# A change to a kernel

A Trainium2 kernel in raw Bass. Each change is traced through the code before it is run; then its result is given, and at the end why.

## The inputs

The reference program's inputs, by name, type and shape:

~~~text
x: float32 [6250, 128]
src: int32 [100000]
dst: int32 [100000]
edge_attr_128: float32 [100000, 128]
edge_type_16: int32 [100000]
edge_type_4: int32 [100000]
edge_weight: float32 [100000]
L0_gnn_Wq1: float32 [128, 128]
L0_gnn_bq1: float32 [128]
L0_gnn_Wk1: float32 [128, 128]
L0_gnn_bk1: float32 [128]
L0_gnn_Wv1: float32 [128, 128]
L0_gnn_bv1: float32 [128]
L0_gnn_We1: float32 [1, 128]
L0_gnn_Ws1: float32 [128, 128]
L0_gnn_bs1: float32 [128]
L0_gnn_Wq2: float32 [128, 128]
L0_gnn_bq2: float32 [128]
L0_gnn_Wk2: float32 [128, 128]
L0_gnn_bk2: float32 [128]
L0_gnn_Wv2: float32 [128, 128]
L0_gnn_bv2: float32 [128]
L0_gnn_We2: float32 [1, 128]
L0_gnn_Ws2: float32 [128, 128]
L0_gnn_bs2: float32 [128]
L1_gnn_W1: float32 [256, 256]
L1_gnn_b1: float32 [256]
L1_gnn_W2: float32 [256, 128]
L1_gnn_b2: float32 [128]
L1_gnn_ln_gamma: float32 [128]
L1_gnn_ln_beta: float32 [128]
L2_gnn_edge_embeddings: float32 [16, 32]
L2_gnn_basis_s: float32 [8, 288]
L2_gnn_coef_s: float32 [16, 8]
L2_gnn_b_s: float32 [16]
L2_gnn_basis_r: float32 [8, 288]
L2_gnn_coef_r: float32 [16, 8]
L2_gnn_b_r: float32 [16]
L3_gnn_W1: float32 [4, 128, 128]
L3_gnn_root1: float32 [128, 128]
L3_gnn_b1: float32 [128]
L3_gnn_W2: float32 [4, 128, 128]
L3_gnn_root2: float32 [128, 128]
L3_gnn_b2: float32 [128]
~~~

## The kernel

This version passes the check below. Parts that the changes do not touch are left out, as marked.

~~~python
from contextlib import ExitStack
import concourse.bass as bass
import numpy as np
from concourse import mybir
F32, BF16, I32 = mybir.dt.float32, mybir.dt.bfloat16, mybir.dt.int32
ALU, ACT, AX = mybir.AluOpType, mybir.ActivationFunctionType, mybir.AxisListType
P = 128
N, E, D = 6250, 100000, 128
H, C = 4, 32
R16, R4, RD, NBASIS = 16, 4, 32, 8
NW = -(-N // P)
NPAD = NW * P
# ... lines 13 to 15 left out
SLOTS = 2 * STEPS
SB = -(-SLOTS // P)
SP = SB * P
CB = 20
CP = CB // 2
NCH = -(-SLOTS // CB)
NCH += NCH % 2
NPAIR = NCH // 2
assert NCH * CB <= SP and CB % 4 == 0
TC = -(-NTP // P)
RP = 56
RC = 8
LAPS = -(-NTP // RP)
TILES = 2 * RP * LAPS
# ... lines 30 to 36 left out
QW = H * KC
ACCW = D + 2 * H
# ... lines 39 to 46 left out
        self.sem, self.base = sem, base
    def at(self, n):
        return self.base + n
def gnn_program(nc, a, out):
    ctx = ExitStack()
    signals = {}
    used = {}
    def signal(name):
        if name not in signals:
            signals[name] = Signal(ctx.enter_context(nc.semaphore(name)), 1 if name in FROM_ONE else 0)
        return signals[name]
    def stage_end(**counts):
        for name, n in counts.items():
            signals[name].base += n
    def dram(name, shape, dt):
        return nc.dram_tensor(name, shape, dt).ap()
    def chain(engine, sig, base=0):
        count = [0]
        def link(ins):
            count[0] += 1
            ins.then_inc(sig.sem, 1)
            engine.wait_ge(sig.sem, sig.at(base + count[0]))
        link.count = count
        return link
    kv_table = dram("kv_table", (NPAD, KVW), F32)
    v_steps = dram("v_steps", (P, NCH * CB * D), F32)
    skip_rows = dram("skip_rows", (P, NW * D), F32)
# ... lines 74 to 79 stand in the diff
        def sb(stack, name, shape, dt=F32):
            used[name] = used.get(name, 0) + 1
            return stack.enter_context(nc.sbuf_tensor(f"{name}_{used[name]}", shape, dt))
        def pb(stack, name, shape, dt=F32):
            used[name] = used.get(name, 0) + 1
            return stack.enter_context(nc.psum_tensor(f"{name}_{used[name]}", shape, dt))
        x = sb(ctx, "x", [P, NW * D])
        ident = sb(ctx, "ident", [P, P])
        iota_row = sb(ctx, "iota_row", [P, P])
        iota_col = sb(ctx, "iota_col", [P, 1])
        ones = sb(ctx, "ones", [P, P])
        window_of = sb(ctx, "window_of", [1, SP // 2], I32)
        pair_of = sb(ctx, "pair_of", [1, SP // 2], I32)
# ... lines 93 to 110 stand in the diff
                ones_b = sb(done, "ones_b", [P, P], BF16)
                steps_row = sb(done, "steps_row", [P, SP])
# ... lines 113 to 115 left out
                last_i = sb(done, "last_i", [P, TC], I32)
                lastw_i = sb(done, "lastw_i", [P, TC], I32)
                last = sb(done, "last", [P, TC])
# ... lines 119 to 128 left out
                tmp = sb(done, "tmp", [P, SP])
                src_t = sb(done, "src_t", [P, SP])
# ... lines 131 to 136 stand in the diff
                ext = sb(done, "ext", [P, 2])
                ext2 = sb(done, "ext2", [2, 1])
                ext_d = sb(done, "ext_d", [2, 2])
                ext_b = sb(done, "ext_b", [P, 4])
                ps_row = pb(done, "ps_row", [P, 1024])
                ps_t = pb(done, "ps_t", [P, 512])
                ps_e = pb(done, "ps_e", [P, 2 * 1024])
                loaded, gathered, chained, counted, turned, copied, stored, ext_s = (
# ... lines 145 to 150 left out
                to_turn = [(dl, dloc_e), (ew_t, ew_e), (et16_t, et16_e), (src_t, src_i)]
                half = SP // 2
                LAYOUT_T = 150
                with nc.Block() as block:
                    @block.sync
                    def _(sp):
                        for name in FROM_ONE:
                            sp.sem_inc(signal(name).sem, 1)
                        loads = [(x[:, :], a["x"]), (ident[:, :], a["c_ident"]), (iota_row[:, :], a["c_iota_row"]),
# ... lines 160 to 164 left out
                        for to, of in loads:
# ... lines 166 to 172 stand in the diff
                        link(dve.memset(ones[:, :], 1.0))
                        link(dve.memset(ones_b[:, :], 1.0))
                        dve.wait_ge(loaded.sem, 16 * 12)
                        link(dve.scalar_tensor_tensor(src4_tiles[:, :], src_tiles[:, :], float(R4), et4_tiles[:, :],
# ... lines 177 to 261 left out
                    def _(act_e):
                        for n, (_, to) in enumerate(to_turn):
                            act_e.wait_ge(turned.sem, n + 2)
                            at = n % 2 * 1024
                            act_e.copy(to[:, :].rearrange("e (p b) -> e b p", b=SB),
                                       ps_e[:, at:at + SP].rearrange("e (b p) -> e b p", b=SB)).then_inc(copied.sem, 1)
                    @block.gpsimd
                    def _(pool):
                        pool.wait_ge(idx_ready.sem, 1)
                        for b in range(SB):
                            at = bass.IndirectOffsetOnAxis(ap=tile_t_i[:, b:b + 1], axis=0)
                            pool.indirect_dma_start(pk[:, b, :, :].rearrange("p f e -> p (f e)"), None,
                                                    a["int_rows"], at).then_inc(gathered.sem, 16)
                            pool.indirect_dma_start(blocked(ew_t)[:, b, :], None, a["ew_rows"], at)\
                                .then_inc(gathered.sem, 16)
        def project(src, w_all, cols, load, n_loads, stores, window, group, n_links, first=None,
                    act_window=None, keep=None):
# ... lines 279 to 335 left out
                    def _(pool):
                        with pool.Fori(0, NG) as g:
                            pool.wait_ge(turned.sem, turned.at(g))
                            pool.tensor_copy(xg[:, :], src[:, bass.ds(g * (G * D), G * D)]).then_inc(got.sem, 1)
# ... lines 340 to 398 left out
                w_all = sb(done, "w_all", [P, 4 * D])
# ... lines 400 to 417 left out
                def first(dve, link):
                    link(dve.memset(kv_out[:, :], 0.0))
# ... lines 420 to 439 left out
        def conv_scores(qsplit, alpha):
            done = ExitStack()
            with done:
# ... lines 443 to 462 left out
                GQ = CB // 4
                with nc.Block() as block:
# ... lines 465 to 480 left out
                    def _(sp):
                        with sp.Fori(0, NPAIR) as i:
                            for k in range(2):
                                sp.wait_ge(gathered[k].sem, gathered[k].at((i + 1) * (16 * CB)))
                                sp.dma_start(v_steps.rearrange("p (s c) -> p s c", c=D)[:, bass.ds((i * 2 + k) * CB, CB), :],
                                             kv4[:, k, :, 0:D]).then_inc(spilled[k].sem, 16)
                                sp.wait_ge(spilled[k].sem, spilled[k].at((i + 1) * 16))
                                sp.sem_inc(values_out[k].sem, 1)
# ... lines 489 to 501 left out
                    def _(pe):
                        with pe.Fori(0, NPAIR) as i:
                            for k in range(2):
# ... lines 505 to 508 left out
                                for q in range(GQ):
# ... lines 510 to 514 left out
                                    for s in range(4):
                                        for part in range(3):
                                            last_mm = pe.matmul(ps4[:, (k * GQ + q) % 2, s, 0:QW], st4[:, k, q * 4 + s, :],
                                                                q_of(ws[(q * 4 + s) // 2], part), start=(part == 0), stop=(part == 2))
                                    last_mm.then_inc(qe_made.sem, 1)
                    @block.vector
                    def _(dve):
                        dve.memset(alpha[:, NCH * CB * H:], 0.0)
                        with dve.Fori(0, NPAIR) as i:
                            for k in range(2):
                                dve.wait_ge(dl_in[k].sem, dl_in[k].at((i + 1) * 16))
                                dve.wait_ge(qe_used.sem, qe_used.at(2 * GQ * i))
                                dve.tensor_scalar(st4[:, k].rearrange("p s e -> p (s e)"), dl3[:, k, :], iota_col[:, :],
                                                  None, ALU.is_equal).then_inc(st_made[k].sem, 1)
# ... lines 529 to 536 left out
                                                  prod3.rearrange("p s (h c) -> p s h c", h=H),
                                                  AX.X, ALU.add).then_inc(summed[k].sem, 1)
# ... lines 539 to 545 stand in the diff
            with done:
                a_t = sb(done, "a_t", [P, heads * SP])
                f_t = sb(done, "f_t", [P, lanes * SP])
# ... lines 549 to 567 left out
                with nc.Block() as block:
                    @block.tensor
                    def _(pe):
                        for h in range(heads):
# ... lines 572 to 576 left out
                            last_mm.then_inc(turned_in.sem, 1)
                        for back in range(2):
                            pe.wait_ge(ready.sem, ready.at(2 * back + 1))
                            pe.transpose(ps_c[0:lanes, 0:P], ends[:, :], ident[:, :])
                            pe.transpose(ps_c[0:lanes, P:2 * P], totals[:, :], ident[:, :]).then_inc(turned.sem, 1)
# ... lines 582 to 678 left out
                    def _(act_e):
                        act_e.wait_ge(ready.sem, ready.at(5))
                        for h in range(heads):
                            act_e.activation(a3[:, h, :], a3[:, h, :], ACT.Exp).then_inc(weighed.sem, 1)
                        for h in range(heads):
                            act_e.wait_ge(out_turned.sem, out_turned.at(h + 1))
                            act_e.copy(s3.rearrange("e (p b) h -> e b p h", b=SB)[:, :, :, h],
                                       ps_a[:, h % 2 * 1024:h % 2 * 1024 + SP].rearrange("e (b p) -> e b p", b=SB))\
# ... lines 687 to 777 stand in the diff
            with done:
                vb = sb(done, "vb", [P, 2 * CB * D])
                pv = sb(done, "pv", [P, 2 * CB * ACCW])
# ... lines 781 to 783 left out
                pv4 = pv[:, :].rearrange("p (k s c) -> p k s c", k=2, s=CB)
# ... lines 785 to 787 left out
                fetched = signal("cs_fetched")
                def fill(block, read):
                    @block.sync
                    def _(sp):
                        with sp.Fori(0, NPAIR) as i:
                            for k in range(2):
# ... lines 794 to 796 left out
                                if with_edges:
                                    sp.wait_ge(read[k].sem, read[k].at(i * CP))
                                    _, ts = nc.values_load_multi_w_load_instructions(
                                        pair_of[0:1, bass.ds((i * 2 + k) * CP, CP)],
                                        engines=(mybir.EngineType.SP,), min_val=0, max_val=NTP)
                                    for m in range(CP):
# ... lines 803 to 813 stand in the diff
                            for k in range(2):
                                pool.wait_ge(read[k].sem, read[k].at(i * CP))
                                pool.wait_ge(v_in[k].sem, v_in[k].at((i + 1) * 16))
                                chunk = bass.ds((i * 2 + k) * CB, CB)
                                for h in range(H):
                                    pool.tensor_tensor(pv4[:, k, :, h * C:(h + 1) * C], vb4[:, k, :, h * C:(h + 1) * C],
                                                       w3[:, chunk, h:h + 1].to_broadcast([P, CB, C]), ALU.mult)\
                                        .then_inc(pv_made[k].sem, 1)
                                pool.tensor_copy(pv4[:, k, :, D:D + H], w3[:, chunk, :]).then_inc(pv_made[k].sem, 1)
                                pool.tensor_tensor(pv4[:, k, :, D + H:ACCW], w3[:, chunk, :],
# ... lines 824 to 830 stand in the diff
                if with_edges:
                    stage_end(cs_e_in0=16 * CP * NPAIR, cs_e_in1=16 * CP * NPAIR)
        def conv_finish(acc, total, y, layer, residual):
            done = ExitStack()
            with done:
# ... lines 836 to 838 left out
                loaded, chained, stored = signal("cf_loaded"), signal("cf_chain"), signal("cf_stored")
# ... lines 840 to 844 left out
                with nc.Block() as block:
                    @block.sync
                    def _(sp):
                        sp.dma_start(we_b[:, :], a[f"L0_gnn_We{layer}"][0, :].partition_broadcast(P)).then_inc(loaded.sem, 16)
                        if total > ACCW:
                            sp.dma_start(agg_rows.rearrange("p (w c) -> p w c", w=NW), acc3[:, :, ACCW:total])\
                              .then_inc(stored.sem, 16)
                            sp.wait_ge(stored.sem, stored.at(16))
                    @block.vector
                    def _(dve):
# ... lines 855 to 858 left out
                        dve.wait_ge(loaded.sem, loaded.at(16))
# ... lines 860 to 920 left out
                    def _(dve):
                        link = chain(dve, chained)
                        norm_steps(dve, link, scratch, y, x, centred, squared)
                        counts["chain"] = link.count[0]
                    @block.scalar
                    def _(act_e):
                        norm_squares(act_e, scratch, y, centred, squared)
                stage_end(ln_chain=counts["chain"], ln_centred=NG, ln_squared=2 * NG)
        def mlp_layer():
            done = ExitStack()
            with done:
# ... lines 932 to 951 left out
                GD = G * D
                HALF = GD // 2
                LINKS = 16
                by_window = lambda t: t[:, :].unsqueeze(1).to_broadcast([P, G, D])
                with nc.Block() as block:
# ... lines 957 to 970 left out
                    def _(pool):
                        pool.wait_ge(loaded.sem, 16 * 8)
                        with pool.Fori(0, NG) as g:
                            pool.wait_ge(turned.sem, turned.at(g * 2))
                            pool.wait_ge(based.sem, based.at(g))
                            pool.tensor_copy(xg[:, 0:GD], x[:, bass.ds(g * GD, GD)]).then_inc(got_x.sem, 1)
                            pool.wait_ge(got_x.sem, got_x.at(g + 1))
                            pool.wait_ge(normed.sem, normed.at(g))
                            pool.tensor_tensor(grouped(base), xg[:, 0:GD].rearrange("p (g c) -> p g c", g=G),
                                               by_window(beta_b), ALU.add).then_inc(based.sem, 1)
# ... lines 981 to 1008 left out
                    def _(pe):
# ... lines 1010 to 1019 left out
                        def products(g, more):
                            pe.wait_ge(xt_ready.sem, xt_ready.at(g * 2 + 2))
                            pe.wait_ge(silued.sem, silued.at(g * 4))
                            for n in range(4):
# ... lines 1024 to 1029 left out
                                last_mm.then_inc(hidden.sem, 1)
# ... lines 1031 to 1033 left out
                            pe.wait_ge(added.sem, added.at(g))
                            for w in range(G):
                                for j in range(2):
                                    last_mm = pe.matmul(ps_y[:, w * D:(w + 1) * D], ht[:, j * GD + w * D:j * GD + (w + 1) * D],
                                                        w2[:, j * D:(j + 1) * D], start=(j == 0), stop=(j == 1))
                            last_mm.then_inc(made.sem, 1)
                            if more:
                                turn(g + 1, 1)
                        pe.wait_ge(loaded.sem, 16 * 8)
# ... lines 1043 to 1048 left out
                    def _(dve):
                        dve.wait_ge(loaded.sem, 16 * 8)
                        with dve.Fori(0, NG) as g:
                            link = chain(dve, chained, g * LINKS)
                            dve.wait_ge(made.sem, made.at(g + 1))
                            dve.tensor_tensor(grouped(y), ps_y[:, 0:GD].rearrange("p (g c) -> p g c", g=G),
                                              by_window(b2_b), ALU.add).then_inc(added.sem, 1)
                            dve.wait_ge(added.sem, added.at(g + 1))
# ... lines 1057 to 1063 left out
                                       g * 2 + 2)
                            assert link.count[0] == LINKS
# ... lines 1066 to 1072 stand in the diff
                coef = sb(done, "coef", [NBASIS, 2 * R16])
                emb = sb(done, "emb", [RD, R16])
                bias_b = sb(done, "bias_b", [P, 2 * R16])
                prod = sb(done, "prod", [RD, 2 * R16])
                ps_w = pb(done, "ps_w", [P, 512])
                ps_r = pb(done, "ps_r", [P, 512])
                loaded, made, chained = signal("rw_loaded"), signal("rw_made"), signal("rw_chain")
                IN = 2 * D + RD
                with nc.Block() as block:
# ... lines 1082 to 1087 stand in the diff
                                      (bias_b[:, n * R16:(n + 1) * R16], a[f"L2_gnn_b_{k}"].partition_broadcast(P))]
                        for to, of in loads:
# ... lines 1090 to 1096 stand in the diff
                                at = (2 * n + m) * R16
                                pe.matmul(ps_w[:, at:at + R16], basis[:, n * IN + m * D:n * IN + (m + 1) * D], c,
                                          start=True, stop=True)
                            last_mm = pe.matmul(ps_r[0:RD, n * R16:(n + 1) * R16], basis[:, n * IN + 2 * D:(n + 1) * IN], c,
                                                start=True, stop=True)
                        last_mm.then_inc(made.sem, 1)
# ... lines 1103 to 1106 left out
                    def _(dve):
                        link = chain(dve, chained)
                        dve.wait_ge(made.sem, 1)
                        link(dve.tensor_copy(wrel[:, :], ps_w[:, 0:4 * R16]))
                        for n in range(2):
                            link(dve.tensor_tensor(prod[:, n * R16:(n + 1) * R16], ps_r[0:RD, n * R16:(n + 1) * R16],
                                                   emb[:, :], ALU.mult))
                        dve.wait_ge(made.sem, 2)
                        link(dve.tensor_tensor(rel_b[:, :], ps_w[:, 256:256 + 2 * R16], bias_b[:, :], ALU.add))
        def relation_project(wrel, rel_b, dsplit, xnm):
            done = ExitStack()
            with done:
# ... lines 1119 to 1124 left out
                def window(dve, y, j):
# ... lines 1126 to 1128 left out
                def group(dve, g, link):
# ... lines 1130 to 1133 left out
                                            parts[:, :].rearrange("p (k g c) -> p g k c", k=3, g=G))
                def stores(g, lo, hi):
# ... lines 1136 to 1142 stand in the diff
                ROUNDS = TILES // (2 * CT)
                TB = 112
                assert TILES % (2 * CT) == 0 and TILES % TB == 0 and TILES // TB * P <= 1024
                idx = sb(done, "idx", [P, 2 * CT], I32)
# ... lines 1147 to 1154 left out
                idx_ready, de_made, chained, turned, copied, stored, back = (signal(n) for n in (
# ... lines 1156 to 1165 left out
                with nc.Block() as block:
                    @block.gpsimd
                    def _(pool):
# ... lines 1169 to 1179 left out
                        pool.wait_ge(stored.sem, 16)
# ... lines 1181 to 1186 left out
                    def _(sp):
                        with sp.Fori(0, NPAIR) as i:
                            for k in range(2):
                                sp.wait_ge(st_made[k].sem, st_made[k].at(i))
                                sp.dma_start(dl3[:, k, :], dloc_slots[0, bass.ds((i * 2 + k) * (CB * P), CB * P)]
                                             .partition_broadcast(P)).then_inc(dl_in[k].sem, 16)
                        sp.wait_ge(copied.sem, 1)
                        sp.dma_start(src_score_rows.rearrange("(b t) e -> t b e", t=TB),
                                     src_rows[:, :].rearrange("t (b e) -> t b e", e=P)).then_inc(stored.sem, 16)
                    @block.scalar
                    def _(act_e):
                        with act_e.Fori(0, ROUNDS) as i:
                            for k in range(2):
                                act_e.wait_ge(gathered[k].sem, gathered[k].at((i + 1) * (16 * CT)))
                                act_e.copy(src_scores[:, bass.ds((i * 2 + k) * CT, CT)], from_src[:, k * CT:(k + 1) * CT])\
                                    .then_inc(kept[k].sem, 1)
                        act_e.wait_ge(turned.sem, 1)
                        act_e.copy(src_rows[:, :], ps_r[0:TB, 0:TILES // TB * P]).then_inc(copied.sem, 1)
# ... lines 1205 to 1244 left out
        def relation_sums(acc, weight, typed):
            done = ExitStack()
            with done:
# ... lines 1248 to 1262 left out
                with nc.Block() as block:
# ... lines 1264 to 1295 left out
                    def _(dve):
# ... lines 1297 to 1313 left out
                        dve.tensor_copy(acc[:, :], ps_a[:, 0:NW * R16]).then_inc(done_all.sem, 1)
                        dve.wait_ge(done_all.sem, done_all.at(1))
        def relation_finish(acc, rel_b, xnm):
            done = ExitStack()
            with done:
# ... lines 1319 to 1327 left out
                with nc.Block() as block:
# ... lines 1329 to 1356 left out
                    def _(act_e):
                        act_e.wait_ge(exp_needed.sem, 1)
# ... lines 1359 to 1365 stand in the diff
                b_b = sb(done, "b_b", [P, D])
                y_out = sb(done, "y_out", [P, G * R4 * D])
                root = sb(done, "root", [P, G * D])
                def load(sp, sig):
# ... lines 1370 to 1375 stand in the diff
                def act_window(act_e, y, j):
                    return act_e.copy(grouped(y_out)[:, j, :], y[:, 0:R4 * D])
                def group(dve, g, link):
                    link(dve.tensor_copy(grouped_at(acc, g), grouped(root)))
# ... lines 1380 to 1388 stand in the diff
                rows_in = sb(done, "rows_in", [P, 2 * RP * D])
                idx_ready, issuing, pairs_in, stepped = (signal(n) for n in ("rg_idx", "issuing", "rg_pairs_in", "rg_stepped"))
# ... lines 1391 to 1393 left out
                def fill(block, read):
                    @block.gpsimd
                    def _(pool):
                        def once_round(i, again):
                            for c in range(RP // RC):
                                pair = i * RP + c * RC
                                if again:
                                    pool.wait_ge(stepped.sem, stepped.at(pair))
# ... lines 1402 to 1414 left out
                    def _(sp):
                        with sp.Fori(0, LAPS) as i:
                            for c in range(RP // RC):
                                sp.wait_ge(gathered[c].sem, gathered[c].at((i + 1) * (16 * 2 * RC)))
                                sp.sem_inc(pairs_in.sem, RC)
# ... lines 1420 to 1424 left out
        def on_vector(emit):
            sig = signal("ov_chain")
# ... lines 1427 to 1429 left out
                def _(dve):
                    link = chain(dve, sig)
                    emit(dve, link)
                    counts["n"] = link.count[0]
# ... lines 1434 to 1436 left out
        for layer in (1, 2):
            total = ACCW + (D if layer == 1 else 0)
            with ExitStack() as conv:
# ... lines 1440 to 1445 left out
                acc = sb(conv, "acc", [P, NW * total])
# ... lines 1447 to 1449 left out
                else:
                    y = sb(conv, "y", [P, NW * D])
                    conv_sums(acc, alpha, False, [(y[:, :], skip_rows), (x[:, :], a["x"])])
                    conv_finish(acc, total, y, layer, residual=True)
                    layer_norm(y)
        if STOP == "L0": return finish(nc, ctx, signal, x, out)
# ... lines 1456 to 1483 stand in the diff
def finish(nc, ctx, signal, x, out):
    stored = signal("out_stored")
    full = N // P
    with nc.Block() as block:
        @block.sync
        def _(sp):
            sp.dma_start(out[0:full * P, :].rearrange("(w p) c -> p w c", p=P),
                         x[:, 0:full * D].rearrange("p (w c) -> p w c", c=D)).then_inc(stored.sem, 16)
            sp.dma_start(out[full * P:N, :], x[0:N - full * P, full * D:(full + 1) * D]).then_inc(stored.sem, 16)
            sp.wait_ge(stored.sem, 32)
# ... lines 1494 to 1508 left out
            "after": by_tile(np.concatenate([dst[1:], outside]), NOWHERE), "src": by_tile(inputs["src"], 0),
# ... lines 1510 to 1518 left out
    last = np.zeros(TC * P, np.int32)
# ... lines 1520 to 1548 left out
~~~

## The check

Each version is built for the chip and then run in the instruction-level simulator with its race detector on. The run must end, and the outputs must be finite and agree with the reference within bounds. A version can fail by a data race, a semaphore race, a deadlock, NaN or inf, wrong values, a read of memory that it has not written, or a refusal by the build. The simulator fills memory that was never written with NaN and refuses most reads of bytes that still belong to an earlier tile. The race detector takes semaphore waits and drains, with what follows from them, as order. Queue order serves between TensorE's matmuls and transposes, except in the row-tile case below; on another engine it does not order a compute instruction's write after an earlier compute instruction's read, whatever the distance. It also counts as data races, when nothing orders them, two engines on one PSUM bank and 32-partition quadrant, reads included; two matmuls from different row tiles of one tiling mode into one bank and quadrant; and two Pool instructions in which different Q7 cores both read or both write the same 16 partitions, the cores being counted from each operand's start partition. A wait on an engine's compute instruction covers its earlier compute instructions. Most reads of SBUF or PSUM bytes last written under another tensor's name are refused, padding included.

## Change 1, to the kernel above

~~~diff
--- before.py
+++ after.py
@@ -74,6 +74,9 @@
     agg_rows = dram("agg_rows", (P, NW * D), F32)
     dloc_slots = dram("dloc_slots", (1, SP * P), BF16)
     score_table = dram("score_table", (NPAD, R16), F32)
+    type_rows = dram("type_rows", (2, P, SP), F32)
+    src16_idx = dram("src16_idx", (P, TILES), I32)
+    src4_idx = dram("src4_idx", (P, TILES), I32)
     src_score_rows = dram("src_score_rows", (TILES, P), F32)
     rel_table = dram("rel_table", (NPAD, R4 * D), F32)
     with ctx:
@@ -93,18 +96,14 @@
         place_of = sb(ctx, "place_of", [1, SP // 2], I32)
         dloc_e = sb(ctx, "dloc_e", [P, SP])
         ew_e = sb(ctx, "ew_e", [P, SP])
-        et16_e = sb(ctx, "et16_e", [P, SP])
         src_i = sb(ctx, "src_i", [P, SP], I32)
-        src16_tiles = sb(ctx, "src16_tiles", [P, TILES], I32)
         tile_t_i = sb(ctx, "tile_t_i", [P, SB], I32)
-        src4_tiles = sb(ctx, "src4_tiles", [P, TILES], I32)
         ewn_e = sb(ctx, "ewn_e", [P, SP])
         reset_t = sb(ctx, "reset_t", [P, SP])
         close_t = sb(ctx, "close_t", [P, SP])
         cumreset_t = sb(ctx, "cumreset_t", [P, SP])
         cumclose_t = sb(ctx, "cumclose_t", [P, SP])
         amask_t = sb(ctx, "amask_t", [P, SP])
-        et16_t = sb(ctx, "et16_t", [P, SP])
         def tables():
             done = ExitStack()
             with done:
@@ -131,6 +130,10 @@
                 dl_b = sb(done, "dl_b", [P, SP], BF16)
                 et16_tiles = sb(done, "et16_tiles", [P, TILES], I32)
                 src_tiles = sb(done, "src_tiles", [P, TILES], I32)
+                et16_e = sb(done, "et16_e", [P, SP])
+                et16_t = sb(done, "et16_t", [P, SP])
+                src16_tiles = sb(done, "src16_tiles", [P, TILES], I32)
+                src4_tiles = sb(done, "src4_tiles", [P, TILES], I32)
                 et4_tiles = sb(done, "et4_tiles", [P, TILES], I32)
                 place = sb(done, "place", [1, SP // 2])
                 lap = sb(done, "lap", [1, SP // 2])
@@ -166,7 +169,12 @@
                             sp.dma_start(to, of).then_inc(loaded.sem, 16)
                         sp.wait_ge(chained.sem, LAYOUT_T)
                         sp.dma_start(dloc_slots.rearrange("o (p e) -> (o p) e", p=P), dl_b[:, :]).then_inc(stored.sem, 16)
-                        sp.wait_ge(stored.sem, 16)
+                        sp.dma_start(src16_idx, src16_tiles[:, :]).then_inc(stored.sem, 16)
+                        sp.dma_start(src4_idx, src4_tiles[:, :]).then_inc(stored.sem, 16)
+                        sp.dma_start(type_rows[1], et16_t[:, :]).then_inc(stored.sem, 16)
+                        sp.wait_ge(copied.sem, len(to_turn))
+                        sp.dma_start(type_rows[0], et16_e[:, :]).then_inc(stored.sem, 16)
+                        sp.wait_ge(stored.sem, 16 * 5)
                     @block.vector
                     def _(dve):
                         link = chain(dve, chained)
@@ -539,7 +547,7 @@
                 stage_end(sc_idx=NCH, sc_gathered0=16 * CB * NPAIR, sc_gathered1=16 * CB * NPAIR, sc_ew_in=NCH,
                           sc_dl_in0=16 * NPAIR, sc_dl_in1=16 * NPAIR, sc_st0=NPAIR, sc_st1=NPAIR, sc_qe_made=NCH * GQ,
                           sc_qe_used=NCH * GQ, sc_summed0=NPAIR, sc_summed1=NPAIR, sc_out0=NPAIR, sc_out1=NPAIR, sc_spilled0=16 * NPAIR, sc_spilled1=16 * NPAIR)
-        def edge_softmax(score, lanes, more_t=None):
+        def edge_softmax(score, lanes, more_t=None, et16_t=None):
             done = ExitStack()
             by_relation = lanes == R16
             heads = 1 if by_relation else H
@@ -687,91 +695,134 @@
                                  .then_inc(out_copied.sem, 1)
                 stage_end(sm_turned_in=heads, sm_taken=heads, sm_chain=edge_softmax.linked, sm_turned=4,
                           sm_out_turned=heads, sm_out_copied=heads, sm_weighed=heads, sm_ready=5)
-        def aggregate(acc, width, rhs, fill, scale=None, extra=None, extra_width=0, clear=True, ring=None):
+        def aggregate(acc, width, rhs, fill, scale=None, extra=None, extra_width=0, clear=True, ring=None, shared=None):
             done = ExitStack()
             with done:
                 RING, AHEAD = 4, 3
+                BANKS = 8
+                LC = 4
+                LS = LC * CP
+                OWN = (0, 3, 6, 9) if shared else tuple(range(CP))
+                given = [m for m in range(CP) if m not in OWN]
+                assert LC * len(OWN) % RING == 0 and LS % BANKS == 0 and NCH % LC == 0
+                lent = sb(done, "lent", [P, 2 * len(given) * 2 * P]) if given else None
+                lent5 = lent[:, :].rearrange("p (k m j n) -> p k m j n", k=2, m=len(given), j=2) if given else None
                 onehot = sb(done, "onehot", [P, RING * 2 * P])
-                ps_s = pb(done, "ps_s", [P, RING * 512])
+                ps_s = pb(done, "ps_s", [P, BANKS * 512])
                 hot, added, cleared = signal("ag_hot"), signal("ag_added"), signal("ag_cleared")
                 read = (signal("ag_read0"), signal("ag_read1"))
                 total = width + extra_width
+                lent_ready = (signal("ag_lent0"), signal("ag_lent1"))
+                lent_chain = signal("ag_lent_chain")
                 one = lambda m, j: onehot[:, (m % RING * 2 + j) * P:(m % RING * 2 + j + 1) * P]
+                def step_of(q):
+                    return q // len(OWN) * CP + OWN[q % len(OWN)]
                 if ring:
                     ring_rows, pairs_in, stepped = ring
                 def wait_step(engine, i, n):
                     if ring:
-                        engine.wait_ge(stepped.sem, stepped.at(i * (2 * CP) + n + 1))
+                        engine.wait_ge(stepped.sem, stepped.at(i * LS + n + 1))
                     elif n < 0:
-                        engine.wait_ge(read[1].sem, read[1].at(i * CP))
+                        engine.wait_ge(read[1].sem, read[1].at(i * (LS // 2)))
                     else:
-                        engine.wait_ge(read[n // CP].sem, read[n // CP].at(i * CP + n % CP + 1))
+                        c, k = divmod(n // CP, 2)
+                        engine.wait_ge(read[k].sem, read[k].at(i * (LS // 2) + c * CP + n % CP + 1))
                 def taken(n):
-                    return stepped if ring else read[n // CP]
+                    return stepped if ring else read[n // CP % 2]
                 with nc.Block() as block:
                     filled = fill(block, read)
                     @block.tensor
                     def _(pe):
-                        with pe.Fori(0, NPAIR) as i:
-                            for n in range(2 * CP):
-                                k, m = divmod(n, CP)
-                                g = i * (2 * CP) + n
+                        with pe.Fori(0, NCH // LC) as i:
+                            for n in range(LS):
+                                c, m = divmod(n, CP)
+                                c, k = divmod(c, 2)
                                 if m == 0:
                                     for sig, per in filled:
-                                        pe.wait_ge(sig[k].sem, sig[k].at((i + 1) * per))
+                                        pe.wait_ge(sig[k].sem, sig[k].at(i * (LC // 2 * per) + (c + 1) * per))
                                     if ring:
                                         _, ts = nc.values_load_multi_w_load_instructions(
-                                            pair_of[0:1, bass.ds(i * (2 * CP) + n, CP)],
+                                            pair_of[0:1, bass.ds(i * LS + n, CP)],
                                             engines=(mybir.EngineType.PE,), min_val=0, max_val=NTP)
                                         _, places = nc.values_load_multi_w_load_instructions(
-                                            place_of[0:1, bass.ds(i * (2 * CP) + n, CP)],
+                                            place_of[0:1, bass.ds(i * LS + n, CP)],
                                             engines=(mybir.EngineType.PE,), min_val=0, max_val=RP - 1)
                                 if ring:
                                     pe.wait_ge(pairs_in.sem, pairs_in.at(ts[m] + 1))
-                                pe.wait_ge(hot.sem, hot.at(g + 1))
-                                pe.wait_ge(added.sem, added.at(i * (2 * CP) + max(n - RING + 1, 0)))
-                                to = ps_s[:, n % RING * 512:n % RING * 512 + total]
+                                if m in OWN:
+                                    q = n // CP * len(OWN) + OWN.index(m)
+                                    pe.wait_ge(hot.sem, hot.at(i * (LC * len(OWN)) + q + 1))
+                                    hots = [one(q, j) for j in range(2)]
+                                else:
+                                    pe.wait_ge(lent_ready[k].sem, lent_ready[k].at(i * (LC // 2) + c + 1))
+                                    hots = [lent5[:, k, given.index(m), j, :] for j in range(2)]
+                                pe.wait_ge(added.sem, added.at(i * LS + max(n - BANKS + 1, 0)))
+                                to = ps_s[:, n % BANKS * 512:n % BANKS * 512 + total]
                                 if extra:
                                     for j in range(2):
-                                        pe.matmul(to[:, width:total], one(n, j), extra(k, 2 * m + j),
+                                        pe.matmul(to[:, width:total], hots[j], extra(k, 2 * m + j),
                                                   start=(j == 0), stop=(j == 1))
                                 for j in range(2):
                                     rows = ring_rows(places[m], j) if ring else rhs(k, 2 * m + j)
-                                    last_mm = pe.matmul(to[:, 0:width], one(n, j), rows, start=(j == 0), stop=(j == 1))
+                                    last_mm = pe.matmul(to[:, 0:width], hots[j], rows, start=(j == 0), stop=(j == 1))
                                 last_mm.then_inc(taken(n).sem, 1)
                     @block.vector
                     def _(dve):
-                        def make_onehots(g, n):
+                        def make_onehots(i, q):
                             for j in range(2):
-                                cell = bass.ds(g * 2 + j, 1)
+                                cell = bass.ds(i * (2 * LS) + step_of(q) * 2 + j, 1)
                                 if scale is None:
-                                    last = dve.tensor_scalar(one(n, j), iota_row[:, :], dloc_e[:, cell], None, ALU.is_equal)
+                                    last = dve.tensor_scalar(one(q, j), iota_row[:, :], dloc_e[:, cell], None, ALU.is_equal)
                                 else:
-                                    last = dve.tensor_scalar(one(n, j), iota_row[:, :], dloc_e[:, cell], scale[:, cell],
+                                    last = dve.tensor_scalar(one(q, j), iota_row[:, :], dloc_e[:, cell], scale[:, cell],
                                                              ALU.is_equal, ALU.mult)
                             last.then_inc(hot.sem, 1)
-                        for n in range(AHEAD):
-                            make_onehots(n, n)
+                        for q in range(AHEAD):
+                            make_onehots(0, q)
                         if clear:
                             dve.memset(acc[:, :], 0.0).then_inc(cleared.sem, 1)
                             dve.wait_ge(cleared.sem, cleared.at(1))
-                        with dve.Fori(0, NPAIR) as i:
-                            for n in range(2 * CP):
-                                k, m = divmod(n, CP)
+                        with dve.Fori(0, NCH // LC) as i:
+                            for n in range(LS):
+                                m = n % CP
                                 if m == 0:
                                     _, ws = nc.values_load_multi_w_load_instructions(
-                                        window_of[0:1, bass.ds(i * (2 * CP) + n, CP)],
+                                        window_of[0:1, bass.ds(i * LS + n, CP)],
                                         engines=(mybir.EngineType.DVE,), min_val=0, max_val=NW - 1)
-                                wait_step(dve, i, n - 1)
-                                make_onehots(i * (2 * CP) + n + AHEAD, n + AHEAD)
+                                if m in OWN:
+                                    q = n // CP * len(OWN) + OWN.index(m)
+                                    wait_step(dve, i, step_of(q - 1))
+                                    make_onehots(i, q + AHEAD)
                                 wait_step(dve, i, n)
-                                dve.wait_ge(added.sem, added.at(i * (2 * CP) + n))
+                                dve.wait_ge(added.sem, added.at(i * LS + n))
                                 at = acc[:, bass.ds(ws[m] * total, total)]
-                                dve.tensor_tensor(at, at, ps_s[:, n % RING * 512:n % RING * 512 + total], ALU.add)\
+                                dve.tensor_tensor(at, at, ps_s[:, n % BANKS * 512:n % BANKS * 512 + total], ALU.add)\
                                    .then_inc(added.sem, 1)
+                    if shared:
+                        @block.scalar
+                        def _(act_e):
+                            first, last = shared
+                            first(act_e)
+                            with act_e.Fori(0, NPAIR) as i:
+                                for k in range(2):
+                                    act_e.wait_ge(read[k].sem, read[k].at(i * CP))
+                                    for m, step in enumerate(given):
+                                        for j in range(2):
+                                            cell = bass.ds(i * (4 * CP) + (k * CP + step) * 2 + j, 1)
+                                            ins = act_e.activation(lent5[:, k, m, j, :], iota_row[:, :], ACT.Abs,
+                                                                   scale=-1.0, bias=dloc_e[:, cell])
+                                    ins.then_inc(lent_chain.sem, 1)
+                                    act_e.wait_ge(lent_chain.sem, lent_chain.at(i * 2 + k + 1))
+                                    whole = lent5[:, k].rearrange("p m j n -> p (m j n)")
+                                    act_e.activation(whole, whole, ACT.Relu, scale=-1.0, bias=ones[:, 0:1])\
+                                         .then_inc(lent_ready[k].sem, 1)
+                            last(act_e)
                 steps = NCH * CP
+                hots_made = NCH * len(OWN) + AHEAD
+                if shared:
+                    stage_end(ag_lent0=NPAIR, ag_lent1=NPAIR, ag_lent_chain=NCH)
                 in_turn = 0 if ring else NPAIR * CP
-                stage_end(ag_hot=steps + AHEAD, ag_read0=in_turn, ag_read1=in_turn, ag_added=steps,
+                stage_end(ag_hot=hots_made, ag_read0=in_turn, ag_read1=in_turn, ag_added=steps,
                           ag_cleared=1 if clear else 0)
         def conv_sums(acc, weight, with_edges, fetch):
             done = ExitStack()
@@ -803,11 +854,6 @@
                                         sp.dma_start(eb4[:, k, 2 * m:2 * m + 2, :],
                                                      a["edge_attr"][bass.ds(ts[m] * (2 * P), 2 * P), :]
                                                      .rearrange("(j e) c -> e j c", j=2)).then_inc(e_in[k].sem, 16)
-                    @block.scalar
-                    def _(act_e):
-                        for to, of in fetch:
-                            act_e.dma_start(to, of).then_inc(fetched.sem, 16)
-                        act_e.wait_ge(fetched.sem, fetched.at(16 * len(fetch)))
                     @block.gpsimd
                     def _(pool):
                         with pool.Fori(0, NPAIR) as i:
@@ -824,7 +870,12 @@
                                                    ew_e[:, chunk].unsqueeze(2).to_broadcast([P, CB, H]), ALU.mult)\
                                     .then_inc(pv_made[k].sem, 1)
                     return [(pv_made, per_pv)] + ([(e_in, 16 * CP)] if with_edges else [])
-                aggregate(acc, ACCW, lambda k, s: pv4[:, k, s, :], fill,
+                def begin_fetch(act_e):
+                    for to, of in fetch:
+                        act_e.dma_start(to, of).then_inc(fetched.sem, 16)
+                def end_fetch(act_e):
+                    act_e.wait_ge(fetched.sem, fetched.at(16 * len(fetch)))
+                aggregate(acc, ACCW, lambda k, s: pv4[:, k, s, :], fill, shared=(begin_fetch, end_fetch),
                           extra=(lambda k, s: eb4[:, k, s, :]) if with_edges else None, extra_width=D if with_edges else 0)
                 stage_end(cs_v_in0=16 * NPAIR, cs_v_in1=16 * NPAIR, cs_pv_made0=per_pv * NPAIR,
                           cs_pv_made1=per_pv * NPAIR, cs_fetched=16 * len(fetch))
@@ -1066,7 +1117,7 @@
                 stage_end(ln_needed=2 * NG, ln_ready=2 * NG)
         def grouped_at(t, g):
             return t[:, bass.ds(g * (G * D), G * D)].rearrange("p (g c) -> p g c", g=G)
-        def relation_weights(wrel, rel_b):
+        def relation_weights(wrel, rel_b, tables_back):
             done = ExitStack()
             with done:
                 basis = sb(done, "basis", [NBASIS, 2 * (2 * D + RD)])
@@ -1082,6 +1133,7 @@
                     @block.sync
                     def _(sp):
                         loads = [(emb[:, :], a["edge_embeddings_t"])]
+                        loads += [(to[:, :], of) for to, of in tables_back]
                         for n, k in enumerate("sr"):
                             loads += [(basis[:, n * IN:(n + 1) * IN], a[f"L2_gnn_basis_{k}"]),
                                       (coef[:, n * R16:(n + 1) * R16], a[f"coef_{k}_t"]),
@@ -1090,7 +1142,7 @@
                             sp.dma_start(to, of).then_inc(loaded.sem, 16)
                     @block.tensor
                     def _(pe):
-                        pe.wait_ge(loaded.sem, 16 * 7)
+                        pe.wait_ge(loaded.sem, 16 * 10)
                         for n in range(2):
                             c = coef[:, n * R16:(n + 1) * R16]
                             for m in range(2):
@@ -1136,7 +1188,7 @@
                     return [(score_table.rearrange("(w p) c -> p w c", p=P)[:, bass.ds(g * G + lo, hi - lo), :],
                              grouped(s_out)[:, lo:hi, :])]
                 project(x, wrel, 4 * R16, lambda sp, sig: None, 0, stores, window, group, 5, keep=keep)
-        def relation_scores(dsplit, score, src_t, typed):
+        def relation_scores(dsplit, score, src_t, typed, src16_tiles, et16_e):
             done = ExitStack()
             with done:
                 CT = 28
@@ -1359,7 +1411,7 @@
                         act_e.activation(rel[:, :], rel[:, :], ACT.Exp).then_inc(exp_ready.sem, 1)
                         norm_squares(act_e, scratch, y, centred, squared)
                 stage_end(ln_centred=NG, ln_squared=2 * NG)
-        def rgcn_project(src, layer, acc):
+        def rgcn_project(src, layer, acc, src4_tiles):
             done = ExitStack()
             with done:
                 w_all = sb(done, "w_all", [P, (R4 + 1) * D])
@@ -1370,6 +1422,7 @@
                     for r in range(R4):
                         sp.dma_start(w_all[:, r * D:(r + 1) * D], a[f"L3_gnn_W{layer}"][r]).then_inc(sig.sem, 16)
                     sp.dma_start(w_all[:, R4 * D:], a[f"L3_gnn_root{layer}"]).then_inc(sig.sem, 16)
+                    sp.dma_start(src4_tiles[:, :], src4_idx).then_inc(sig.sem, 16)
                     sp.dma_start(b_b[:, :], a[f"L3_gnn_b{layer}"].partition_broadcast(P)).then_inc(sig.sem, 16)
                 def window(dve, y, j):
                     return dve.tensor_tensor(grouped(root)[:, j, :], y[:, R4 * D:], b_b[:, :], ALU.add)
@@ -1380,9 +1433,9 @@
                 def stores(g, lo, hi):
                     return [(rel_table.rearrange("(w p) c -> p w c", p=P)[:, bass.ds(g * G + lo, hi - lo), :],
                              grouped(y_out)[:, lo:hi, :])]
-                project(src, w_all, (R4 + 1) * D, load, R4 + 2, stores, window, group, 1,
+                project(src, w_all, (R4 + 1) * D, load, R4 + 3, stores, window, group, 1,
                         act_window=act_window)
-        def rgcn_sums(acc):
+        def rgcn_sums(acc, src4_tiles):
             done = ExitStack()
             with done:
                 idx = sb(done, "idx", [P, 2 * RP], I32)
@@ -1456,28 +1509,32 @@
         mlp_layer()
         with ExitStack() as rel:
             rel_b = sb(rel, "rel_b", [P, 2 * R16])
+            et16_e = sb(rel, "et16_e", [P, SP])
+            et16_t = sb(rel, "et16_t", [P, SP])
             xnm = sb(rel, "xnm", [P, NW * 2 * R16])
             score = sb(rel, "score", [P, SP])
             src_t = sb(rel, "src_t", [P, SP])
             acc = sb(rel, "acc", [P, NW * R16])
             typed = sb(rel, "typed", [P, SP * R16], BF16)
             with ExitStack() as scoring:
+                src16_tiles = sb(scoring, "src16_tiles", [P, TILES], I32)
                 wrel = sb(scoring, "wrel", [P, 4 * R16])
                 dsplit = sb(scoring, "dsplit", [P, NW * 3 * R16], BF16)
-                relation_weights(wrel, rel_b)
+                relation_weights(wrel, rel_b, ((src16_tiles, src16_idx), (et16_e, type_rows[0]), (et16_t, type_rows[1])))
                 relation_project(wrel, rel_b, dsplit, xnm)
-                relation_scores(dsplit, score, src_t, typed)
-            edge_softmax(score, R16, src_t)
+                relation_scores(dsplit, score, src_t, typed, src16_tiles, et16_e)
+            edge_softmax(score, R16, src_t, et16_t)
             relation_sums(acc, score, typed)
             relation_finish(acc, rel_b, xnm)
         with ExitStack() as rgcn:
+            src4_tiles = sb(rgcn, "src4_tiles", [P, TILES], I32)
             acc1 = sb(rgcn, "acc1", [P, NW * D])
             acc2 = sb(rgcn, "acc2", [P, NW * D])
-            rgcn_project(x, 1, acc1)
-            rgcn_sums(acc1)
+            rgcn_project(x, 1, acc1, src4_tiles)
+            rgcn_sums(acc1, src4_tiles)
             on_vector(lambda dve, link: link(dve.tensor_scalar(acc1[:, :], acc1[:, :], 0.0, None, ALU.max)))
-            rgcn_project(acc1, 2, acc2)
-            rgcn_sums(acc2)
+            rgcn_project(acc1, 2, acc2, src4_tiles)
+            rgcn_sums(acc2, src4_tiles)
             on_vector(lambda dve, link: link(dve.tensor_tensor(acc2[:, :], acc2[:, :], x[:, :], ALU.add)))
             layer_norm(acc2)
         finish(nc, ctx, signal, x, out)
~~~

### Trace

1. Hunks in order.
- DRAM: `type_rows`, `src16_idx` and `src4_idx` are added.
- `et16_e`, `et16_t`, `src16_tiles` and `src4_tiles` leave `ctx` and become locals of `tables`.
- `tables` on SP: four more stores on `stored`, a wait on `copied`, and a final wait of `16 * 5`.
- `edge_softmax` takes `et16_t`.
- `aggregate`: Fori over `NCH // LC` with 40 steps, `ps_s` of 8 banks, `OWN` and `given` steps, `lent`, and three new semaphores. A scalar block is added when `shared`.
- `conv_sums`: its scalar block becomes `begin_fetch` and `end_fetch`.
- `relation_weights`: three more loads, wait of 16 * 10.
- `relation_scores`, `rgcn_project` and `rgcn_sums` take tiles as arguments; `R4 + 3` loads.
- The tail allocates the tiles in `rel`, `scoring` and `rgcn`.

2. Sizes. E = 100000 gives 782 tiles of 128, so about 391 pairs. `LAPS` is then 7 and `TILES` 784, which satisfies the asserts on `2 * CT` = 56 and `TB` = 112. STEPS is in lines left out; about 391 + 48 = 439 gives SLOTS 878, SP 896, NCH 44, NPAIR 22. `NCH % LC` is 0, `LS` = 40 is a multiple of 8, and `LC * len(OWN)` is 16 or 40, both multiples of 4. The new asserts hold under that estimate.

3. Stores in `tables`. `src4_tiles` is written at an early link of the chain. SP waits `chained.sem, LAYOUT_T` = 150 before storing both index tables and `et16_t`. Is `et16_t` complete by link 150? Its writer is left out. It is one of the `to_turn` sources, and the name LAYOUT_T fits the point at which those are ready, but the printed lines do not prove it. `et16_e` is written by the third ACT copy, and `sp.wait_ge(copied.sem, len(to_turn))` waits for all four. Nothing printed makes ACT wait on `stored`, so SP closes no cycle. Five DMAs of 16 make 80, and only that full total is waited for.

4. Reloads. `relation_weights` has emb 1, tables 3 and 2 × 3 others, which is 10 loads. `pe.wait_ge(loaded.sem, 16 * 10)` takes the full count, so the new tensors have landed before that block ends. They are written whole under their new names: `[P, TILES]` and `[P, SP]` match the DRAM shapes. In `rgcn_project` the loads are four W, root, src4 and b: 7 = `R4 + 3`. The second call overwrites `src4_tiles` after the block of the first `rgcn_sums`. Python names: `et16_e`, `et16_t` and `src16_tiles` are again assigned in `gnn_program`'s scope before the relation functions run, and `src4_tiles` before `rgcn_project` and `rgcn_sums` run, so a leftover closure in an unseen line of these would also resolve there.

5. Own one-hots, shared case. `OWN` = 0, 3, 6, 9. DVE makes q = 0, 1, 2 before the loop. At n = 0, q = 0: `step_of(-1)` is -10 + 9 = -1, and `wait_step` uses `read[1].at(i * 20)`. Two chunks of k = 1 per trip, ten steps each, make 20, so this is the end of the previous trip. It then makes q = 3 at step 9 in slot 3. At n = 3, q = 1 it waits for step 0 and overwrites slot 0 with q = 4, which is step 10. On the last trip i = 10, n = 39, q = 15 makes q = 18, step 46, cells 800 + 92 and 893, below 896. The slot phase carries over because 16 % 4 = 0. PE waits for `hot.at(i * 16 + q + 1)`, and the total is 3 + 11 × 16 = 179 = 44 × 4 + 3, as in `hots_made`.

6. Without `shared`, `OWN` is all ten, so q = n and `step_of(q)` = q. The last cells are 800 + 84 and 885, inside SP. The ring waits become `stepped.at(i * 40 + n + 1)`, matching one increment per step. `hots_made` is 443.

7. PSUM. Eight banks of 512 fp32 fill all 16 KiB. No other PSUM tensor appears in the printed lines around `aggregate`, and `ctx` shows only SBUF. PE at n = 8 waits for `added` ≥ 1, so DVE has finished with bank 0. At n = 39 it waits for 32, so step 31, the previous user of bank 7, is done. For n ≤ 7 of a later trip it waits for all steps of the earlier trips (`i * LS`, plus 0). Could DVE read a bank that PE is writing? DVE may be reading steps n-7 to n-1, and those banks differ from n % 8. Widths of 264 at most fit one bank. In each bank the `extra` group ends before the `width` group starts, and their columns are disjoint, so the second start leaves the first sums intact as data.

8. Accumulation. `dve.wait_ge(added.sem, added.at(i * LS + n))` precedes each add, so two adds to one window are ordered. PE's read of each one-hot is covered by `wait_step`.

9. Filled waits and `read`. PE uses `c, k` from n // 10: n = 0, 10, 20, 30 give (0,0), (0,1), (1,0), (1,1). `i * (2 * per) + (c + 1) * per` therefore counts occurrence 2i + c, which is the fill's own `i` over NPAIR. `taken` increments `read[n // CP % 2]`, 220 in all for each k, matching `in_turn`.

10. The lent one-hots. `given` = 1, 2, 4, 5, 7, 8, so each k holds 12 matrices of 128 columns. ACT at (i, k) waits `read[k].at(i * CP)`: PE has finished every step of the previous k chunk, including its last use of lent rows. Twelve Abs activations write, and the last increments `lent_chain`. A wait on an engine's compute instruction covers its earlier compute instructions, so all twelve are finished before the in-place Relu. The counter i * 2 + k + 1 runs 1, 2, 3 to 44 = NCH. Relu increments `lent_ready[k]` to i + 1; PE waits for 2i' + c + 1, the same occurrence. The next Abs on that half follows PE's reads, which followed Relu, so the write after write is ordered too.

11. Values. Abs gives |dloc - iota| and Relu(1 - that) is 1 at equality and 0 at integer distance 1 or more; padding gives 0. Cells: i * 40 + (k * 10 + step) * 2 + j; the last is 840 + 36 + 1 = 877. The ScalarE page of the Trainium skill gives `func(scale * in + bias)` with a `[128,1]` pointer bias, and it says that both functions sit in every table set. The bias address holds a loop register. DVE's scalar `dloc_e[:, cell]` has the same form, but that is a different engine and does not settle whether the builder accepts it on ACT; the printed lines leave that open. `ones` and `iota_row` stand in `ctx` and are written by `tables`.

12. Deadlock and fetch. ACT issues the fetch DMAs without waiting, then makes lent half 0 and half 1 freely, then follows `read`. PE at n = 1 needs `lent_ready[0]` ≥ 1, which depends on nothing from PE. DVE's look-ahead waits only for earlier own steps. `end_fetch` comes after the loop, takes the full count and holds up nobody. No second scalar block is left in `fill`.

13. Space. `lent` is 2 × 6 × 2 × 128 × 4 = 12288 bytes. `ctx` loses 2 × 896 × 4 + 2 × 784 × 4 = 13440, so the convolution has 1152 bytes more room. In `tables` the sum is unchanged, and the relation and rgcn stages hold no more than before.

14. Registers. The trip holds 40 steps, so PE in the ring loads 8 sets of ten values instead of 4, and DVE 4 instead of 2. Only one chunk's values are in use at a time; how the builder reuses registers is not shown. This stays a modest risk of refusal.

15. Weighing. No certain fault was met. Open points are register demand, the register-held ACT bias, and link 150 for `et16_t`. The riskiest new access is ACT's rewrite of `lent` against PE's stationary reads, closed by `act_e.wait_ge(read[k].sem, read[k].at(i * CP))`. The forecast is a pass, with a build refusal as the main alternative.

Verdict before the run: it passes the check (chance of passing: 77 in 100).

### Result

The version passed the check.

## Why change 1 passed

A near version failed with a data race:

~~~text
PsumBankConflict: PSUM bank conflict (core 0): DVE READ(ps_s_2) and the earlier PE WRITE(ps_s_2) both use PSUM bank 0, partitions 0-31, and nothing orders them: the earlier instruction is PE instruction #7432 and engine DVE is only synchronized with PE instructions through #7428.
Prior Instruction I-5222 :  PE Matmult out=[dt.float32@ps_s_2_set+272:[[3584, 128], [1, 136]]] in=[dt.float32@pv_2_set+680:[[5440, 128], [1, 136]], dt.float32@lent_2_set+384:[[3072, 128], [1, 128]]] start_tensor_calc=False stop_tensor_calc=True tile_size=(128, 128) tile_position=(0, 0)  update:S[ag_read0]++1
[cut]
~~~

From that version to this one (the hunks that bear on the fault; one other is left out):

~~~diff
--- before.py
+++ after.py
@@ -700,17 +700,17 @@
             with done:
                 RING, AHEAD = 4, 3
-                total = width + extra_width
-                per_bank = min(512 // total, 3)
-                PLACES = (5, 10, 20)[per_bank - 1]
-                place_at = lambda n: n % PLACES // per_bank * 512 + n % PLACES % per_bank * total
+                BANKS = 8
+                LC = 4
+                LS = LC * CP
                 OWN = (0, 3, 6, 9) if shared else tuple(range(CP))
                 given = [m for m in range(CP) if m not in OWN]
-                assert (2 * len(OWN)) % RING == 0 and (2 * CP) % PLACES == 0
+                assert LC * len(OWN) % RING == 0 and LS % BANKS == 0 and NCH % LC == 0
                 lent = sb(done, "lent", [P, 2 * len(given) * 2 * P]) if given else None
                 lent5 = lent[:, :].rearrange("p (k m j n) -> p k m j n", k=2, m=len(given), j=2) if given else None
                 onehot = sb(done, "onehot", [P, RING * 2 * P])
-                ps_s = pb(done, "ps_s", [P, -(-PLACES // per_bank) * 512])
+                ps_s = pb(done, "ps_s", [P, BANKS * 512])
                 hot, added, cleared = signal("ag_hot"), signal("ag_added"), signal("ag_cleared")
                 read = (signal("ag_read0"), signal("ag_read1"))
+                total = width + extra_width
                 lent_ready = (signal("ag_lent0"), signal("ag_lent1"))
                 lent_chain = signal("ag_lent_chain")
@@ -722,39 +722,41 @@
                 def wait_step(engine, i, n):
                     if ring:
-                        engine.wait_ge(stepped.sem, stepped.at(i * (2 * CP) + n + 1))
+                        engine.wait_ge(stepped.sem, stepped.at(i * LS + n + 1))
                     elif n < 0:
-                        engine.wait_ge(read[1].sem, read[1].at(i * CP))
+                        engine.wait_ge(read[1].sem, read[1].at(i * (LS // 2)))
                     else:
-                        engine.wait_ge(read[n // CP].sem, read[n // CP].at(i * CP + n % CP + 1))
+                        c, k = divmod(n // CP, 2)
+                        engine.wait_ge(read[k].sem, read[k].at(i * (LS // 2) + c * CP + n % CP + 1))
                 def taken(n):
-                    return stepped if ring else read[n // CP]
+                    return stepped if ring else read[n // CP % 2]
                 with nc.Block() as block:
                     filled = fill(block, read)
                     @block.tensor
                     def _(pe):
-                        with pe.Fori(0, NPAIR) as i:
-                            for n in range(2 * CP):
-                                k, m = divmod(n, CP)
+                        with pe.Fori(0, NCH // LC) as i:
+                            for n in range(LS):
+                                c, m = divmod(n, CP)
+                                c, k = divmod(c, 2)
                                 if m == 0:
                                     for sig, per in filled:
-                                        pe.wait_ge(sig[k].sem, sig[k].at((i + 1) * per))
+                                        pe.wait_ge(sig[k].sem, sig[k].at(i * (LC // 2 * per) + (c + 1) * per))
                                     if ring:
                                         _, ts = nc.values_load_multi_w_load_instructions(
-                                            pair_of[0:1, bass.ds(i * (2 * CP) + n, CP)],
+                                            pair_of[0:1, bass.ds(i * LS + n, CP)],
                                             engines=(mybir.EngineType.PE,), min_val=0, max_val=NTP)
                                         _, places = nc.values_load_multi_w_load_instructions(
-                                            place_of[0:1, bass.ds(i * (2 * CP) + n, CP)],
+                                            place_of[0:1, bass.ds(i * LS + n, CP)],
                                             engines=(mybir.EngineType.PE,), min_val=0, max_val=RP - 1)
                                 if ring:
                                     pe.wait_ge(pairs_in.sem, pairs_in.at(ts[m] + 1))
                                 if m in OWN:
-                                    q = k * len(OWN) + OWN.index(m)
-                                    pe.wait_ge(hot.sem, hot.at(i * (2 * len(OWN)) + q + 1))
+                                    q = n // CP * len(OWN) + OWN.index(m)
+                                    pe.wait_ge(hot.sem, hot.at(i * (LC * len(OWN)) + q + 1))
                                     hots = [one(q, j) for j in range(2)]
                                 else:
-                                    pe.wait_ge(lent_ready[k].sem, lent_ready[k].at(i + 1))
+                                    pe.wait_ge(lent_ready[k].sem, lent_ready[k].at(i * (LC // 2) + c + 1))
                                     hots = [lent5[:, k, given.index(m), j, :] for j in range(2)]
-                                pe.wait_ge(added.sem, added.at(i * (2 * CP) + max(n - PLACES + 1, 0)))
-                                to = ps_s[:, place_at(n):place_at(n) + total]
+                                pe.wait_ge(added.sem, added.at(i * LS + max(n - BANKS + 1, 0)))
+                                to = ps_s[:, n % BANKS * 512:n % BANKS * 512 + total]
                                 if extra:
                                     for j in range(2):
@@ -782,19 +783,19 @@
                             dve.memset(acc[:, :], 0.0).then_inc(cleared.sem, 1)
                             dve.wait_ge(cleared.sem, cleared.at(1))
-                        with dve.Fori(0, NPAIR) as i:
-                            for n in range(2 * CP):
-                                k, m = divmod(n, CP)
+                        with dve.Fori(0, NCH // LC) as i:
+                            for n in range(LS):
+                                m = n % CP
                                 if m == 0:
                                     _, ws = nc.values_load_multi_w_load_instructions(
-                                        window_of[0:1, bass.ds(i * (2 * CP) + n, CP)],
+                                        window_of[0:1, bass.ds(i * LS + n, CP)],
                                         engines=(mybir.EngineType.DVE,), min_val=0, max_val=NW - 1)
                                 if m in OWN:
-                                    q = k * len(OWN) + OWN.index(m)
+                                    q = n // CP * len(OWN) + OWN.index(m)
                                     wait_step(dve, i, step_of(q - 1))
                                     make_onehots(i, q + AHEAD)
                                 wait_step(dve, i, n)
-                                dve.wait_ge(added.sem, added.at(i * (2 * CP) + n))
+                                dve.wait_ge(added.sem, added.at(i * LS + n))
                                 at = acc[:, bass.ds(ws[m] * total, total)]
-                                dve.tensor_tensor(at, at, ps_s[:, place_at(n):place_at(n) + total], ALU.add)\
+                                dve.tensor_tensor(at, at, ps_s[:, n % BANKS * 512:n % BANKS * 512 + total], ALU.add)\
                                    .then_inc(added.sem, 1)
                     if shared:
~~~

The place most easily broken is PE filling a PSUM bank that DVE is still adding from. Here `to = ps_s[:, n % BANKS * 512:...]` gives each step a bank of its own. `pe.wait_ge(added.sem, added.at(i * LS + max(n - BANKS + 1, 0)))` holds step n until step n - 8, the bank's last user, has been added. For n = 0 to 7 of a later trip it waits for all steps of the earlier trips. DVE can then lag only on steps n - 7 to n - 1, all in other banks.

The near version packed places: with total 136, `per_bank` was 3 and `PLACES` 20, so steps 0, 1 and 2 shared bank 0. Its wait covered reuse of a place after 20 steps, not of a bank. The message's write at `ps_s_2_set+272` is place 2 (2 × 136), and `pv_2_set+680` is slot 5, step 2. DVE, ordered only through #7428, was reading bank 0; likely step 0's columns, two matmuls a step before #7432. The columns are disjoint, yet the bank is one. The check counts two engines on one bank and quadrant as a race. The PSUM page of the Trainium skill agrees, disjoint columns included.

The trace in hindsight. The forecast was right. Step 7 decided it: it asked whether DVE could read a bank that PE is writing, and its waits recount (1 at n = 8, 32 at n = 39). The pass settles, for the build, step 14's register demand and step 11's register-held ACT bias, and for the simulator step 3's doubt about `et16_t` at link 150. Step 2's sizes rest on an estimate of STEPS, and steps 5, 6, 9, 10, 11 and 13 use it. Nothing here was run on a chip.

To carry over. When a change alters how steps are laid out in PSUM, check the writer's wait against the last reader of the whole bank and quadrant, not of the columns. Disjoint columns in one bank still collide between PE and DVE.
